# A change to a kernel

A Trainium2 kernel in raw Bass. Each change is traced through the code before it is run; then its result is given, and at the end why.

## The inputs

The reference program's inputs, by name, type and shape:

~~~text
x: float32 [3125, 128]
src: int32 [103125]
dst: int32 [103125]
edge_attr_32: float32 [103125, 32]
L0_gnn_Wq: float32 [256, 128]
L0_gnn_bq: float32 [256]
L0_gnn_Wk: float32 [256, 128]
L0_gnn_bk: float32 [256]
L0_gnn_Wv: float32 [256, 128]
L0_gnn_bv: float32 [256]
L0_gnn_We: float32 [256, 32]
L0_gnn_Wskip: float32 [128, 128]
L0_gnn_bskip: float32 [128]
L0_gnn_ln1_g: float32 [128]
L0_gnn_ln1_b: float32 [128]
L0_gnn_W1: float32 [256, 128]
L0_gnn_b1: float32 [256]
L0_gnn_W2: float32 [128, 256]
L0_gnn_b2: float32 [128]
L0_gnn_ln2_g: float32 [128]
L0_gnn_ln2_b: float32 [128]
L1_gnn_W0: float32 [128, 256]
L1_gnn_as0: float32 [4, 64]
L1_gnn_ad0: float32 [4, 64]
L1_gnn_b0: float32 [256]
L1_gnn_W1: float32 [256, 256]
L1_gnn_as1: float32 [4, 64]
L1_gnn_ad1: float32 [4, 64]
L1_gnn_b1: float32 [256]
L1_gnn_W2: float32 [256, 128]
L1_gnn_as2: float32 [4, 32]
L1_gnn_ad2: float32 [4, 32]
L1_gnn_b2: float32 [128]
L2_gnn_base_w_src: float32 [128, 128]
L2_gnn_spline_w_src: float32 [128, 128, 11]
L2_gnn_base_w_dst: float32 [128, 128]
L2_gnn_spline_w_dst: float32 [128, 128, 11]
L2_gnn_double_attn: float32 [1, 4, 32]
L2_gnn_bias: float32 [128]
L2_gnn_prelu_a: float32 []
L3_gnn_Wq: float32 [4, 128, 32]
L3_gnn_Wk: float32 [4, 128, 32]
L3_gnn_Wv: float32 [4, 128, 32]
~~~

## The kernel

This version passes the check below. Parts that the changes do not touch are left out, as marked.

~~~python
from contextlib import ExitStack
import numpy as np
import concourse.bass as bass
from concourse import mybir
F32 = mybir.dt.float32
I32 = mybir.dt.int32
BF16 = mybir.dt.bfloat16
ALU = mybir.AluOpType
ACT = mybir.ActivationFunctionType
X = mybir.AxisListType.X
P = 128
N = 3125
E = 103125
EROWS = -(-E // P)
NB = -(-N // P)
NP_ = NB * P
NO_NODE = 8191
G = 5
NG = NB // G
NEG = -1e30
LOW = -1e38
NEG_SLOPE = 0.2
# ... lines 23 to 38 stand in the diff
        self.nc = nc
        self.keep = ExitStack()
        self.gather_sems = {n: self.keep.enter_context(nc.semaphore(n))
                            for n in ["row_in", "edges_in"] + [f"got{b}" for b in range(SLOTS)]}
# ... lines 43 to 46 left out
class Phase:
# ... lines 48 to 57 left out
    def sb(self, name, shape, dt=F32):
        return self.stack.enter_context(self.nc.sbuf_tensor(f"{self.name}_{name}", shape, dt))
    def ps(self, name, shape, dt=F32):
        return self.stack.enter_context(self.nc.psum_tensor(f"{self.name}_{name}", shape, dt))
# ... lines 62 to 71 left out
        self.eng, self.sem, self.steps, self.k, self.base, self.first = eng, sem, steps, 0, 0, steps is None
# ... lines 73 to 84 left out
    def link(self, ins):
        self.k += 1
        ins.then_inc(self.sem, 1)
        self.eng.wait_ge(self.sem, self.base + self.k)
# ... lines 89 to 96 left out
def behind(eng, sem, value):
    if not (isinstance(value, int) and value <= 0):
        eng.wait_ge(sem, value)
def bcast(ap, shape, axis):
    return ap.unsqueeze(axis).to_broadcast(shape)
def prepare(c, T, x_in, heads_in, dst_rows, pairs, W, table):
# ... lines 103 to 114 left out
    before = ph.sb("before", [NB, 1])
# ... lines 116 to 122 left out
    S = ph.sb("S", [P, NB + 1])
# ... lines 124 to 135 left out
    e0 = ph.sb("e0", [P, QK])
    e0i = ph.sb("e0i", [P, QK], I32)
    blk128 = ph.sb("blk128", [P, QK])
    gp = ph.sb("gp", [P, QK, HALO, 2], I32)
# ... lines 140 to 147 left out
    meta_row = ph.sb("meta_row", [1, QN, 6])
    firsts = ph.sb("firsts", [1, NCH])
    pt = ph.ps("pt", [P, 8, 512])
    node_in = NodeIn(c, T, ph, pt, W, table)
    d_pen = c.dram("d_pen", [2 * QN, P + 1])
# ... lines 153 to 155 left out
    with nc.Block() as block:
# ... lines 157 to 177 left out
        def _(sp):
            sp.dma_start(heads_i[:], heads_in.partition_broadcast(NB)).then_inc(s("heads_in"), 16)
# ... lines 180 to 185 left out
            sp.dma_start(T.d_rel.rearrange("(k q) e -> q k e", k=QK), rel_b[:]).then_inc(s("rel_out"), 16)
            sp.wait_ge(s("penf"), 1)
            rows = d_pen.rearrange("(k q u) e -> u q k e", k=QK, u=2)
            for u in range(2):
                sp.dma_start(rows[u], penf[:, :, u * P:u * P + P + 1]).then_inc(s("pen_out"), 16)
            sp.wait_ge(s("meta"), 6)
            sp.dma_start(d_meta.rearrange("(k q) o -> q k o", k=QK), meta[:]).then_inc(s("meta_out"), 16)
# ... lines 193 to 203 stand in the diff
        @block.tensor
        def _(pe):
            pe.wait_ge(s("masks"), 1)
            pe.wait_ge(s("beginB"), 1)
# ... lines 208 to 220 left out
            pe.wait_ge(s("firsts"), 1)
            pe.wait_ge(s("cols"), 6)
            pe.matmul(pt[:, 5, 0:NCH], T.ones[:], firsts[:], start=True, stop=True).then_inc(s("firsts_ps"), 1)
# ... lines 224 to 226 left out
        def _(v):
# ... lines 228 to 239 left out
            by_head = lambda ap: ap[0:4 * ROW, 0:4 * ROW].rearrange("p (h t) -> p h t", h=4)
# ... lines 241 to 272 left out
            v.tensor_copy(e0i[:], e0[:]).then_inc(s("e0i"), 1)
# ... lines 274 to 276 left out
            v.nop(nofuse=True).then_inc(s("meta"), 1)
# ... lines 278 to 287 left out
            v.tensor_copy(srcf[:], gp[:, :, 1:GE + 1, 0]).then_inc(s("srcf"), 1)
            ch.link(v.tensor_tensor(newf[:], dstf[:, :, 1:GE + 2], dstf[:, :, 0:GE + 1], ALU.not_equal))
            v.tensor_scalar(penf[:], newf[:], LOW, None, ALU.mult).then_inc(s("penf"), 1)
            v.tensor_scalar(later, newf[:, :, 0:GE], 0.0, NEG, ALU.is_equal, ALU.mult).then_inc(s("later"), 1)
            v.wait_ge(s("penf"), 1)
            for u in range(2):
                v.tensor_reduce(meta[:, :, 2 + u], penf[:, :, u * P:u * P + P], X, ALU.min).then_inc(s("meta"), 1)
                v.tensor_reduce(meta[:, :, 4 + u], penf[:, :, u * P + 1:u * P + P + 1], X, ALU.min
                                ).then_inc(s("meta"), 1)
            for n, tab in enumerate((T.rel, T.src, T.flag)):
                for u in range(2):
                    v.wait_ge(s("cols_ps"), 2 * n + u + 1)
# ... lines 300 to 313 stand in the diff
                node_in.vector(v, in_ch, i)
        @block.scalar
        def _(a):
# ... lines 317 to 320 left out
def message_pass(c, T, name, kind, H, C, W, F, table, nd, acc, attr=None, att=None, ring=None, own_to=None):
# ... lines 322 to 324 left out
    gat, conv, dot, gatv2 = [kind == k for k in ("gat", "conv", "dot", "gatv2")]
    HT = H * ROW
    kept = ring
    ring = ph.sb("ring", [P, RING, CT, W]) if kept is None else kept.rearrange("p (r t) w -> p r t w", r=RING)
    rel_row = ph.sb("rel_row", [P, 4, GC // 4, 2 * P], BF16)
    OHB = 2 if conv else 4
    ohT = ph.sb("ohT", [P, OHB, 2, P], BF16 if gat else F32)
    oh = ph.sb("oh", [P, 4, 2, P])
    offT = ph.sb("offT", [P, 2, 2 * P], BF16)
    EXB, SCB = {"gat": (2, 4), "conv": (2, 3), "dot": (3, 3), "gatv2": (3, 3)}[kind]
    ixb = ph.sb("ixb", [P, RING, CT], I32)
    lg = ph.sb("lg", [P, RING if conv else 1, HT])
    shrink = ph.sb("shrink", [P, H])
    ex_ps = ph.ps("ex_ps", [P, 4 if conv else EXB, 512])
    sc_ps = ph.ps("sc_ps", [P, SCB, 512])
    mx_ps = ph.ps("mx_ps", [P, 512])
    if not conv:
        off = ph.sb("off", [P, 2, 2, P], BF16)
    if gatv2:
        z = ph.sb("z", [P, 2, 2, F])
        raw = ph.sb("raw", [P, H * CT])
        inval = ph.sb("inval", [P, CT])
        top1 = ph.sb("top1", [P, 1])
# ... lines 348 to 350 left out
    else:
        low = ph.sb("low", [P, HT])
        shrink_log = ph.sb("shrink_log", [P, H])
        fwd, bwd, whole = [ph.sb(n, [HT, P]) for n in ("fwd", "bwd", "whole")]
# ... lines 355 to 358 left out
        pen = ph.sb("pen", [HT, P + 1])
        V_T, ROWS, INTO, WHOLE, DELTA = 0, P, 352, 360, 480
        row_of = lambda d: mx_ps[0:1, ROWS + d * HT:ROWS + (d + 1) * HT]
    by_head = lambda ap: ap.rearrange("p (h t) -> p h t", h=H)
    tiles_of = lambda ap: by_head(ap)[:, :, 0:CT]
    if gat:
        ex_sum = ph.sb("ex_sum", [P, CT, 8])
        sums = ph.sb("sums", [P, HT])
        leaky = ph.sb("leaky", [P, HT])
        own = ph.sb("own", [P, HT])
        low_own = ph.sb("low_own", [P, HT])
    if not gatv2:
        p_sb = ph.sb("p_sb", [P, RING, HT])
    if dot:
        spare = T.flag[:]
        prod = spare[:, 0:4 * P].rearrange("p (b u f) -> p b u f", b=2, u=2)
        raw = spare[:, 4 * P:4 * P + HT]
# ... lines 376 to 392 stand in the diff
                        width = P if conv else W
# ... lines 394 to 465 stand in the diff
                    behind(v, s("logits"), 2 * n)
                    for u in range(2):
                        t = 2 * g + u
# ... lines 469 to 486 stand in the diff
                            behind(v, s("by_v"), i)
                        v.wait_ge(s("prod"), n + 1)
# ... lines 489 to 502 stand in the diff
                        v.scalar_tensor_tensor(val[:, :, :, 0:C], val[:, :, :, 0:C], 0.0,
                                               bcast(att[:].rearrange("p (h c) -> p h c", h=H), [P, 2, H, C], 1),
                                               ALU.max, ALU.mult).then_inc(s("bent"), 1)
                    if at == 2:
# ... lines 507 to 509 left out
                        v.tensor_reduce(raw[:, 2 * g * H:(2 * g + 2) * H].rearrange("p (u h) -> p u h", u=2), val, X, ALU.add
                                        ).then_inc(s("logits"), 1)
            def messages(i, r, g):
                if conv:
                    return
                if g == 0:
                    v.wait_ge(s("p"), (2 if gat else 1) * (i + 1))
                rows = ring[:, r, 2 * g:2 * g + 2, :]
                if gatv2:
                    rows = rows.rearrange("p u (h c) -> p u h c", h=H)
                    val = rows[:, :, :, 0:C]
                    v.tensor_tensor(val, val, rows[:, :, :, C:].to_broadcast([P, 2, H, C]), ALU.mult
                                    ).then_inc(s("msg"), 1)
                    return
                val = rows[:, :, W - F:].rearrange("p u (h c) -> p u h c", h=H)[:, :, :, 0:C + 1]
# ... lines 525 to 574 stand in the diff
                    v.wait_ge(s("passes"), 2 * ch + 2)
                    v.nop(nofuse=True)
                    v.tensor_tensor_scan(fwd[:], pen[:, 0:P], v_T, LOW, ALU.add, ALU.max).then_inc(s("ends"), 1)
                    v.tensor_tensor_scan(bwd[:, ::-1], pen[:, 1:P + 1][:, ::-1], v_T[:, ::-1], LOW, ALU.add, ALU.max
# ... lines 579 to 586 left out
                if at == 5:
# ... lines 588 to 593 left out
                    v.tensor_tensor(whole[:], fwd[:], bwd[:], ALU.max).then_inc(s("whole"), 1)
                if at == 7:
# ... lines 596 to 598 left out
                    if gat:
                        v.tensor_tensor(low_own[:], own[:], maxima, ALU.subtract).then_inc(s("low"), 1)
# ... lines 601 to 603 left out
                if at == 9:
                    v.wait_ge(s("delta_all"), ch + 1)
                    v.nop(nofuse=True)
                    coming = lg[0:1, (r + 1) % RING if conv else 0, :]
                    v.tensor_copy(by_head(coming)[:, :, CT + 1], by_head(runs[:, 0, 0:HT])[:, :, CT])
                    v.tensor_scalar(shrink_log[:], mx_ps[:, DELTA:DELTA + H], 0.0, T.chosen[:, bass.ds(ch, 1)],
                                    ALU.min, ALU.mult).then_inc(s("shrink_log"), 1)
# ... lines 611 to 623 stand in the diff
                    mc.link(v.tensor_tensor(most[:, 1:2], most[:, 0:1], most[:, 2:3], ALU.max))
                    mc.link(v.tensor_tensor(delta[:, 1:2], most[:, 0:1], most[:, 1:2], ALU.subtract))
                    mc.link(v.tensor_copy(most[:, 0:1], most[:, 1:2]))
                    v.tensor_scalar(delta[:, 0:1], most[:, 1:2], -1.0, None, ALU.mult).then_inc(s("delta"), 1)
                if at == 3:
                    v.wait_ge(s("delta_all"), ch + 1)
                    v.nop(nofuse=True)
# ... lines 631 to 654 stand in the diff
                    if g == 1 and sums_:
                        shrink_sums(i - 2)
            if gat:
                v.memset(leaky[:], LOW)
# ... lines 659 to 661 left out
            v.memset(acc, 0.0).then_inc(s("added"), SCB)
            if conv:
                v.memset(ring[:, :, :, W - 1:W], 1.0)
            if gatv2:
                v.memset(most[:], LOW).then_inc(s("blank"), 1)
            else:
# ... lines 668 to 680 stand in the diff
                pe.nop(nofuse=True)
                if gat:
# ... lines 683 to 718 stand in the diff
                    pe.nop(nofuse=True)
                    pe.transpose(mx_ps[0:HT, V_T:V_T + P], lg[:, r if conv else 0, :], T.ident[:]).then_inc(s("v_T"), 1)
                if at == 2:
# ... lines 722 to 731 left out
                if at == 6:
                    pe.wait_ge(s("whole"), ch + 1)
                    pe.nop(nofuse=True)
                    pe.transpose(mx_ps[:, WHOLE:WHOLE + HT], whole[:], T.ident[0:HT, 0:HT]).then_inc(s("whole_T"), 1)
# ... lines 736 to 740 left out
            def all_maximum(ch, at):
                if at == 0:
                    pe.wait_ge(s("by_v"), ch + 1)
                    pe.nop(nofuse=True)
                    pe.transpose(mx_ps[0:1, 0:P], top1[:], T.ident[:]).then_inc(s("v_T"), 1)
                if at == 2:
                    pe.wait_ge(s("delta"), ch + 1)
# ... lines 748 to 837 stand in the diff
                a.wait_ge(s("shrink_log"), ch + 1)
# ... lines 839 to 847 stand in the diff
                    if maxima and g == 11 and not gatv2:
                        shrinks(i - 1)
            for r in range(RING):
                indices(r, r)
# ... lines 852 to 857 left out
    def __init__(self, c, T, name, acc=None, ph=None, pt=None):
        self.c, self.T, self.nc = c, T, c.nc
# ... lines 860 to 871 left out
    def norm_vector(self, v, ch, i, src, out, tag, relu=False, gain=None, shift=None):
# ... lines 873 to 876 left out
        v.nop(nofuse=True)
# ... lines 878 to 903 left out
        self.T, self.W, self.s, self.pt, self.table = T, W, ph.sem, pt, table
# ... lines 905 to 949 left out
def project_weights(v, s, w, HC, a_src, a_dst, prod, heads=4):
# ... lines 951 to 977 left out
def node_after_conv(c, T, W, acc, table):
    H, C, HC = 2, 160, 256
# ... lines 980 to 1000 left out
    h, hT = sb("h", [P, G, P]), sb("hT", [P, G, P])
    rows = sb("rows", [P, G, 4, 66])
    ab, own8 = sb("ab", [P, NB, 8]), sb("own8", [P, NB, 8])
    prod = sb("prod", [P, 2, 1, HC])
# ... lines 1005 to 1007 left out
    with c.nc.Block() as block:
# ... lines 1009 to 1172 left out
        def _(a):
# ... lines 1174 to 1187 left out
            def take_up(i):
                a.wait_ge(s("up_ps"), i + 1)
                for m in range(2):
                    a.activation(up[:, m, 0:4, :], pt[:, m, :].rearrange("p (g n) -> p g n", g=4), ACT.Identity,
                                 bias=w["b1"][:, m:m + 1])
# ... lines 1193 to 1201 left out
            for k in range(NG + 1):
                if k < NG:
                    take_sums(k)
                if k:
# ... lines 1206 to 1210 left out
                    a.copy(hT[:, 4, :], pt[:, 6, P:2 * P]).then_inc(s("hT"), 1)
                if k < NG:
# ... lines 1213 to 1215 left out
                    a.copy(h1T[:, 4, :], pt[:, 1, 0:P]).then_inc(s("h1T"), 1)
# ... lines 1217 to 1221 left out
def with_self_loop(v, ch, i, acc, own, loop_part, total, rden, H, C):
    grp = acc[:, i * G:(i + 1) * G]
    mine = own[:, i * G:(i + 1) * G, :].rearrange("p g (h c) -> p g h c", h=H)
# ... lines 1225 to 1229 left out
def node_between_gats(c, T, W, name, bias_n, w_n, as_n, ad_n, HC, acc, ring, table):
    H, C = 4, 64
    CO = HC // H
    ph = Phase(c, name)
    s, sb = ph.sem, ph.sb
    pt = ph.ps("pt", [P, 8, 512])
    acc = acc.rearrange("p b (h c) -> p b h c", h=H)
    w = sb("w", [P, 2, HC + 8])
    bias = sb("bias", [P, 2])
# ... lines 1239 to 1253 stand in the diff
    with c.nc.Block() as block:
        @block.sync
        def _(sp):
            sp.dma_start(w[:, :, 0:HC], W[w_n]).then_inc(s("weights_in"), 16)
            for k, t in vecs.items():
                sp.dma_start(t[:], W[vec_of[k]].partition_broadcast(P)).then_inc(s("weights_in"), 16)
            sp.dma_start(bias[:], W[bias_n]).then_inc(s("bias_in"), 16)
            for i in range(NG):
                sp.wait_ge(s("rows"), i + 1)
# ... lines 1263 to 1267 left out
        def _(gp):
            for i in range(NG):
                mine = own[:, blocks(i), :].rearrange("p g (h c) -> p g h c", h=H)
# ... lines 1271 to 1275 left out
        def _(v):
            ch = Chain(v, s("dve"))
            ch.begin(0)
            def divided(i):
                here = total[:, i % 2]
# ... lines 1281 to 1357 left out
def node_kan(c, T, W, acc, own, table, att):
    H, C = 4, 32
    HC = H * (C + 1)
# ... lines 1361 to 1370 left out
    total = sb("total", [P, G, H, C + 1])
# ... lines 1372 to 1376 left out
    hT, ex = sb("hT", [P, G * P]), sb("ex", [P, G * P])
# ... lines 1378 to 1382 left out
    rows = sb("rows", [P, G, HC])
# ... lines 1384 to 1555 left out
def node_after_kan(c, T, W, acc, table):
    H, C = 4, 32
# ... lines 1558 to 1560 left out
    bias = d.sb("bias", [P, P])
# ... lines 1562 to 1569 left out
    hT = d.sb("hT", [P, G, P])
    rows = d.sb("rows", [P, G, P + H * (C + 1)])
    val = rows[:, :, P:].rearrange("p g (h c) -> p g h c", h=H)
# ... lines 1573 to 1633 left out
def node_out(c, T, acc, out):
    H, C = 4, 32
# ... lines 1636 to 1664 left out
    T = Tables()
    T.ident = c.sb("ident", [P, P])
    T.ones = c.sb("ones", [1, P])
    T.iota = c.sb("iota", [P, P])
    T.turn = c.sb("turn", [4 * ROW, 4 * ROW])
    T.pid = c.sb("pid", [P, 1])
    T.one = c.sb("one", [P, 1])
    T.xs = c.sb("xs", [P, NB, P])
    T.hs = c.sb("hs", [P, NB, P])
    T.src = c.sb("src", [P, 2 * QN], I32)
    T.rel = c.sb("rel", [P, 2 * QN])
    T.flag = c.sb("flag", [P, 2 * QN])
    T.blk = c.sb("blk", [1, QN], I32)
    T.e0 = c.sb("e0", [1, QN], I32)
    T.chosen = c.sb("chosen", [P, NCH])
    T.pen = c.sb("pen", [4 * ROW, NCH + 1, P + 1])
    T.pent = c.sb("pent", [1, NCH + 1, 2, ROW])
    T.nd24 = c.sb("nd24", [P, NB, 24], BF16)
    T.d_rel = c.dram("d_rel", [QN, GE], BF16)
    tab = {w: c.dram(f"tab{w}", [NP_, w]) for w in (128, 264, 136, 132, 260)}
    sums = ExitStack()
    acc = c.sb("acc322", [P, NB, 322], stack=sums)
    nodes = ExitStack()
    T.nd322 = c.sb("nd322", [P, NB, 322], stack=nodes)
# ... lines 1689 to 1696 left out
    for n, after in (("gat0", ("mid0", "L1_b0", "L1_W1", "L1_as1", "L1_ad1", 256)),
                     ("gat1", ("mid1", "L1_b1", "L1_W2", "L1_as2", "L1_ad2", 128))):
# ... lines 1699 to 1702 left out
    spare = acc[:, NB * 136:].rearrange("p (b f) -> p b f", f=136)
    message_pass(c, T, "gat2", "gat", 4, 32, 136, 136, tab[136], T.nd24[:], sums_of(136), own_to=spare)
    T.nd = c.sb("nd", [P, NB, 132])
# ... lines 1706 to 1713 left out
    src, dst = a["src"], a["dst"]
# ... lines 1715 to 1763 left out
~~~

## The check

Each version is built for the chip and then run in the instruction-level simulator with its race detector on. The run must end, and the outputs must be finite and agree with the reference within bounds. A version can fail by a data race, a semaphore race, a deadlock, NaN or inf, wrong values, a read of memory that it has not written, or a refusal by the build. The simulator fills memory that was never written with NaN and refuses most reads of bytes that still belong to an earlier tile.

## Change 1, to the kernel above

~~~diff
--- before.py
+++ after.py
@@ -23,16 +23,22 @@
 GE = 2 * P
 CT = 24
 GC = CT // 2
-NCH = 36
-NGR = NCH * GC
+NGR = (E + NB * (GE - 1)) // GE
+SIZES = [GC] * 34 + [7, 6, 6]
+NCH = len(SIZES)
+BASE = [sum(SIZES[:k]) for k in range(NCH + 1)]
+SHORT = [k for k in range(NCH) if SIZES[k] < GC]
+FULL = SHORT[0]
+RG = 3
 QK = 4
 QN = QK * P
 RING = 3
+OWN_AT = NCH % RING * CT
 SLOTS = RING * GC
 HALO = GE + 2
 EPAIRS = E + 1 + GE + 2
 ROW = CT + 2
-assert NGR >= (E + NB * (GE - 1)) // GE and QN >= NGR + 2 and NCH % RING == 0 and GC % 4 == 0
+assert BASE[NCH] == NGR and QN >= NGR + 2 and SHORT == list(range(FULL, NCH)) and SIZES == sorted(SIZES)[::-1]
 assert NB % G == 0
 class Ctx:
     def __init__(self, nc):
@@ -193,11 +199,14 @@
             sp.wait_ge(s("pen_out"), 32)
             sp.wait_ge(s("pen_blank"), 1)
             for h in range(4):
-                sp.dma_start(T.pen[h * ROW:h * ROW + CT, 0:NCH, :],
-                             d_pen[0:NCH * CT, :].rearrange("(c t) e -> t c e", t=CT)).then_inc(s("pen_in"), 16)
+                sp.dma_start(T.pen[h * ROW:h * ROW + CT, 0:FULL, :],
+                             d_pen[0:FULL * CT, :].rearrange("(c t) e -> t c e", t=CT)).then_inc(s("pen_in"), 16)
+                for k in SHORT:
+                    sp.dma_start(T.pen[h * ROW:h * ROW + 2 * SIZES[k], k, :],
+                                 d_pen[2 * BASE[k]:2 * BASE[k + 1], :]).then_inc(s("pen_in"), 16)
             sp.wait_ge(s("meta_out"), 16)
             sp.dma_start(meta_row[:], d_meta.rearrange("q o -> (q o)").unsqueeze(0)).then_inc(s("meta_in"), 16)
-            sp.wait_ge(s("pen_in"), 64)
+            sp.wait_ge(s("pen_in"), 64 * (1 + len(SHORT)))
             sp.wait_ge(s("meta_in"), 16)
             sp.wait_ge(s("rel_out"), 16)
             sp.wait_ge(s("x_in"), 32)
@@ -300,14 +309,22 @@
                     v.tensor_copy(cols(tab[:], u), pt[:, 5 + (2 * n + u) % 3, :]).then_inc(s("cols"), 1)
             node_in.vector(v, in_ch, 1)
             v.wait_ge(s("cols"), 6)
-            v.tensor_copy(firsts[:], T.rel[0:1, 0:NCH * CT].rearrange("p (c t) -> p c t", t=CT)[:, :, 0]
+            for k in SHORT:
+                v.tensor_copy(firsts[:, k:k + 1], T.rel[0:1, 2 * BASE[k]:2 * BASE[k] + 1])
+            v.tensor_copy(firsts[:, 0:FULL], T.rel[0:1, 0:FULL * CT].rearrange("p (c t) -> p c t", t=CT)[:, :, 0]
                           ).then_inc(s("firsts"), 1)
             v.wait_ge(s("meta_in"), 16)
             v.tensor_copy(T.blk[:], meta_row[:, :, 0])
             v.tensor_copy(T.e0[:], meta_row[:, :, 1])
-            per_tile = meta_row[:, 0:NGR, :].rearrange("p (c g) o -> p c g o", g=GC)
-            v.tensor_copy(T.pent[:, 0:NCH, 0, 1:CT + 1].rearrange("p c (g u) -> p c g u", u=2), per_tile[:, :, :, 2:4])
-            v.tensor_copy(T.pent[:, 0:NCH, 1, 0:CT].rearrange("p c (g u) -> p c g u", u=2), per_tile[:, :, :, 4:6])
+            for d in range(2):
+                at = 1 - d
+                whole = meta_row[:, 0:BASE[FULL], 2 + 2 * d:4 + 2 * d].rearrange("p (c g) o -> p c g o", g=GC)
+                v.tensor_copy(T.pent[:, 0:FULL, d, at:CT + at].rearrange("p c (g u) -> p c g u", u=2), whole)
+                for k in SHORT:
+                    n = 2 * SIZES[k]
+                    v.tensor_copy(T.pent[:, k, d, at:n + at].rearrange("p (g u) -> p g u", u=2),
+                                  meta_row[:, BASE[k]:BASE[k + 1], 2 + 2 * d:4 + 2 * d])
+                    v.memset(T.pent[:, k, d, n + at:CT + at], 0.0)
             v.wait_ge(s("firsts_ps"), 1)
             v.tensor_scalar(T.chosen[:], pt[:, 5, 0:NCH], T.pid[:], None, ALU.is_equal).then_inc(s("chosen"), 1)
             for i in range(2, NG):
@@ -376,17 +393,19 @@
     if conv:
         junk = ph.sb("junk", [P, 2, H, W])
         msgs = ph.sb("msgs", [P, 2, 2, F])
-    READY = SLOTS
+    tiles_in = lambda ap, ct: by_head(ap)[:, :, 0:ct]
     def steps(eng, step):
         for i in range(NCH + 2):
             step(i, i % RING, i // RING, i < NCH, 0 < i <= NCH, i > 1, i > 2)
     with nc.Block() as block:
         @block.gpsimd
         def _(gp):
-            def chunk(ch, r):
+            for ch in range(NCH):
+                r = ch % RING
                 gp.wait_ge(s("ix"), ch + 1)
-                for g in range(GC):
-                    gp.wait_ge(s("scat"), ch * GC + g + 1)
+                for g in range(SIZES[ch]):
+                    if ch >= RING:
+                        gp.wait_ge(s("scat"), BASE[ch - RING] + g + 1)
                     gp.nop(nofuse=True)
                     for u in range(2):
                         t = 2 * g + u
@@ -394,72 +413,63 @@
                         gp.indirect_dma_start(out=ring[:, r, t, 0:width], out_offset=None, in_=table[:, :],
                                               in_offset=bass.IndirectOffsetOnAxis(ap=ixb[:, r, t:t + 1], axis=0)
                                               ).then_inc(s(f"got{r * GC + g}"), 16)
-            for r in range(RING):
-                chunk(r, r)
-            with gp.Fori(1, NCH // RING) as j:
-                for r in range(RING):
-                    chunk(j * RING + r, r)
         @block.sync
         def _(sp):
-            def landed(use, r):
-                for g in range(GC):
-                    sp.wait_ge(s(f"got{r * GC + g}"), 32 * use + 32)
+            def landed(ch):
+                for g in range(SIZES[ch]):
+                    sp.wait_ge(s(f"got{ch % RING * GC + g}"), 32 * (ch // RING) + 32)
                 sp.nop(nofuse=True).then_inc(s("chunk_in"), 1)
-            def chunk(j, r):
-                ch = j * RING + r
-                if gat and r:
-                    landed(j, r - 1)
-                elif gat and not isinstance(j, int):
-                    landed(j - 1, RING - 1)
-                for g in range(GC):
-                    if g % (GC // 4) == 0:
-                        b = g // (GC // 4)
-                        behind(sp, s("ohT"), ch * GC + g - GC + GC // 4)
-                        sp.dma_start(rel_row[:, b].rearrange("p g e -> p (g e)"),
-                                     T.d_rel[bass.ds(ch * GC + g, GC // 4), :].rearrange("g e -> (g e)")
-                                     .partition_broadcast(P)).then_inc(s(f"rel_in{b}"), 16)
-                    if conv:
-                        n = (j * RING + r) * GC + g
-                        first = sp.value_load(T.e0[0:1, bass.ds(n, 1)], min_val=0, max_val=E)
-                        sp.wait_ge(s("scat"), n + 1)
-                        sp.dma_start(ring[:, r, 2 * g:2 * g + 2, P:P + 32],
-                                     attr[bass.ds(first, GE), :].rearrange("(u p) f -> p u f", p=P)
-                                     ).then_inc(s(f"attr_in{r * GC + g}"), 16)
+            def numbers(k):
+                behind(sp, s("ohT"), RG * (k - 3))
+                sp.dma_start(rel_row[:, k % 4].rearrange("p g e -> p (g e)"),
+                             T.d_rel[RG * k:RG * (k + 1), :].rearrange("g e -> (g e)").partition_broadcast(P)
+                             ).then_inc(s(f"rel_in{k % 4}"), 16)
+            def attributes(ch, r, g):
+                n = BASE[ch] + g
+                first = sp.value_load(T.e0[0:1, bass.ds(n, 1)], min_val=0, max_val=E)
+                if ch >= RING:
+                    sp.wait_ge(s("scat"), BASE[ch - RING] + g + 1)
+                sp.dma_start(ring[:, r, 2 * g:2 * g + 2, P:P + 32],
+                             attr[bass.ds(first, GE), :].rearrange("(u p) f -> p u f", p=P)
+                             ).then_inc(s(f"attr_in{r * GC + g}"), 16)
             def own_rows(i, to):
                 sp.dma_start(to[:, i * G:(i + 1) * G, :], rows_of(table, i)).then_inc(s("own_in"), 16)
-            for r in range(RING):
-                chunk(0, r)
-            if own_to is not None:
-                for i in range(NG):
-                    own_rows(i, own_to)
-            with sp.Fori(1, NCH // RING) as j:
-                for r in range(RING):
-                    chunk(j, r)
+            for ch in range(NCH):
+                for g in range(SIZES[ch]):
+                    if (BASE[ch] + g) % RG == 0:
+                        numbers((BASE[ch] + g) // RG)
+                    if conv:
+                        attributes(ch, ch % RING, g)
+                if gat and ch:
+                    landed(ch - 1)
+                if ch == RING and own_to is not None:
+                    for i in range(NG):
+                        own_rows(i, own_to)
             if gat:
-                landed(NCH // RING - 1, RING - 1)
+                landed(NCH - 1)
             if kept is not None:
                 for i in range(NG):
-                    last = (i + 1) * G - 1
-                    sp.wait_ge(s("scat"), READY + (NCH - RING + last // CT + 1) * GC)
-                    own_rows(i, kept)
+                    sp.wait_ge(s("scat"), BASE[NCH - RING + ((i + 1) * G - 1) // CT + 1])
+                    own_rows(i, kept[:, OWN_AT:])
             if gat:
                 sp.wait_ge(s("own_in"), 16 * NG)
             for b in range(4):
-                sp.wait_ge(s(f"rel_in{b}"), 16 * NCH)
+                sp.wait_ge(s(f"rel_in{b}"), 16 * len(range(b, -(-NGR // RG), 4)))
             if conv:
                 for b in range(SLOTS):
-                    sp.wait_ge(s(f"attr_in{b}"), 16 * (NCH // RING))
+                    uses = [ch for ch in range(b // GC, NCH, RING) if SIZES[ch] > b % GC]
+                    sp.wait_ge(s(f"attr_in{b}"), 16 * len(uses))
         @block.vector
         def _(v):
             mc = Chain(v, s("dve_max"), {"gat": 5, "dot": 2, "conv": 2, "gatv2": 6}[kind])
             def one_hot(i, g):
-                m = i * GC + g
+                m = BASE[i] + g
                 for u in range(2):
-                    last = v.tensor_scalar(oh[:, g % 4, u, :], T.iota[:], T.rel[:, bass.ds(m * 2 + u, 1)], None,
+                    last = v.tensor_scalar(oh[:, m % 4, u, :], T.iota[:], T.rel[:, bass.ds(m * 2 + u, 1)], None,
                                            ALU.is_equal)
                 last.then_inc(s("oh"), 1)
             def logits(i, r, g, use, at):
-                n = i * GC + g
+                n = BASE[i] + g
                 if conv and at == 0:
                     v.wait_ge(s(f"got{r * GC + g}"), 32 * use + 32)
                     v.wait_ge(s(f"attr_in{r * GC + g}"), 16 * use + 16)
@@ -469,18 +479,18 @@
                         v.wait_ge(s("ex"), 2 * n + u + 1)
                         for h in range(H):
                             last = v.scalar_tensor_tensor(junk[:, u, h, :], ring[:, r, t, :], 1.0,
-                                                          ex_ps[:, 2 * (g % 2) + u, h * W:(h + 1) * W], ALU.mult, ALU.mult,
+                                                          ex_ps[:, 2 * (n % 2) + u, h * W:(h + 1) * W], ALU.mult, ALU.mult,
                                                           accum_out=lg[:, r, h * ROW + t:h * ROW + t + 1])
                         last.then_inc(s("logits"), 1)
                 if dot:
-                    val = prod[:, g % 2]
+                    val = prod[:, n % 2]
                     if at == 0:
                         v.wait_ge(s(f"got{r * GC + g}"), 32 * use + 32)
                         v.wait_ge(s("ex"), n + 1)
                         behind(v, s("logits"), n - 1)
                         v.nop(nofuse=True)
                         v.tensor_tensor(val, ring[:, r, 2 * g:2 * g + 2, 0:P],
-                                        ex_ps[:, g % EXB, 0:2 * P].rearrange("p (u f) -> p u f", u=2), ALU.mult
+                                        ex_ps[:, n % EXB, 0:2 * P].rearrange("p (u f) -> p u f", u=2), ALU.mult
                                         ).then_inc(s("prod"), 1)
                     if at == 1:
                         if g == 0:
@@ -489,14 +499,14 @@
                         v.tensor_reduce(tiles_of(raw).rearrange("p h t -> p t h")[:, 2 * g:2 * g + 2, :],
                                         val.rearrange("p u (h c) -> p u h c", h=H), X, ALU.add).then_inc(s("logits"), 1)
                 if gatv2:
-                    val = z[:, g % 2].rearrange("p u (h c) -> p u h c", h=H)
+                    val = z[:, n % 2].rearrange("p u (h c) -> p u h c", h=H)
                     if at == 0:
                         v.wait_ge(s(f"got{r * GC + g}"), 32 * use + 32)
                         v.wait_ge(s("ex"), n + 1)
                         behind(v, s("logits"), n - 1)
                         v.nop(nofuse=True)
-                        v.tensor_tensor(z[:, g % 2], ring[:, r, 2 * g:2 * g + 2, :],
-                                        ex_ps[:, g % EXB, 0:2 * F].rearrange("p (u f) -> p u f", u=2), ALU.add
+                        v.tensor_tensor(z[:, n % 2], ring[:, r, 2 * g:2 * g + 2, :],
+                                        ex_ps[:, n % EXB, 0:2 * F].rearrange("p (u f) -> p u f", u=2), ALU.add
                                         ).then_inc(s("z"), 1)
                     if at == 1:
                         v.wait_ge(s("z"), n + 1)
@@ -525,50 +535,56 @@
                 w = tiles_of(p_sb[:, r, :]).rearrange("p h t -> p t h")[:, 2 * g:2 * g + 2, :]
                 v.tensor_tensor(val, val, bcast(w, [P, 2, H, C + 1], 3), ALU.mult).then_inc(s("msg"), 1)
             def add(i, g):
-                m = i * GC + g
+                m = BASE[i] + g
                 block_of = v.value_load(T.blk[0:1, bass.ds(m, 1)], min_val=0, max_val=NB - 1)
-                v.wait_ge(s("scat"), READY + m + 1)
+                v.wait_ge(s("scat"), m + 1)
                 v.nop(nofuse=True)
                 v.wait_ge(s("added"), m + SCB)
                 here = acc[:, bass.ds(block_of, 1), :].rearrange("p o f -> p (o f)")
-                v.tensor_tensor(here, here, sc_ps[:, g % SCB, 0:F], ALU.add).then_inc(s("added"), 1)
+                v.tensor_tensor(here, here, sc_ps[:, m % SCB, 0:F], ALU.add).then_inc(s("added"), 1)
             def shrink_sums(ch):
                 v.wait_ge(s("shrink"), ch + 1)
                 if gatv2:
-                    v.wait_ge(s("added"), ch * GC + SCB)
+                    v.wait_ge(s("added"), BASE[ch] + SCB)
                     v.tensor_scalar(acc, acc, shrink[:, 0:1], None, ALU.mult).then_inc(s("shrunk"), 1)
                 else:
-                    block_of = v.value_load(T.blk[0:1, bass.ds(ch * GC, 1)], min_val=0, max_val=NB - 1)
+                    block_of = v.value_load(T.blk[0:1, bass.ds(BASE[ch], 1)], min_val=0, max_val=NB - 1)
                     v.nop(nofuse=True)
-                    v.wait_ge(s("added"), ch * GC + SCB)
+                    v.wait_ge(s("added"), BASE[ch] + SCB)
                     here = acc[:, bass.ds(block_of, 1), :].rearrange("p o (h c) -> p (o h) c", h=H)
                     v.tensor_tensor(here, here, bcast(shrink[:], [P, H, F // H], 2), ALU.mult).then_inc(s("shrunk"), 1)
                 v.wait_ge(s("shrunk"), ch + 1)
             def node_maxima(ch, r, at):
                 base = leaky[:] if gat else lg[:, r if conv else 0, :]
                 v_T = mx_ps[0:HT, V_T:V_T + P]
+                ct = 2 * SIZES[ch]
                 if at == -1:
                     mc.begin(ch)
+                    if ct < CT:
+                        for of in [leaky[:], own[:]] if gat else []:
+                            v.memset(by_head(of)[:, :, ct:CT], LOW)
+                        v.memset(by_head(lg[:, r if conv else 0, :])[:, :, ct:CT], LOW).then_inc(s("short"), 1)
+                        v.wait_ge(s("short"), ch - FULL + 1)
                     if gat:
                         v.wait_ge(s("chunk_in"), ch + 1)
-                        v.wait_ge(s("ex"), GC * ch + GC)
+                        v.wait_ge(s("ex"), BASE[ch + 1])
                         v.nop(nofuse=True)
                         mc.link(v.tensor_reduce(ex_sum[:].rearrange("p (b t) k -> p b t k", b=2),
                                                 ex_ps[:, 0:2, 0:12 * CT].rearrange("p b (t k j) -> p b t k j", k=8, j=3),
                                                 X, ALU.add))
-                        a_s = ring[:, r, :, :].rearrange("p t (h c) -> p h t c", h=H)[:, :, :, C + 1]
-                        of = ex_sum[:].rearrange("p t (o h) -> p o h t", o=2)
-                        mc.link(v.tensor_tensor(tiles_of(sums[:]), a_s, of[:, 0], ALU.add))
-                        v.scalar_tensor_tensor(tiles_of(leaky[:]), tiles_of(sums[:]), NEG_SLOPE, tiles_of(sums[:]),
-                                               ALU.mult, ALU.max)
-                        mc.link(v.tensor_tensor(tiles_of(own[:]), of[:, 1],
-                                                bcast(T.flag[:, bass.ds(ch * CT, CT)], [P, H, CT], 1), ALU.add))
-                        v.tensor_tensor(tiles_of(lg[:, 0, :]), tiles_of(leaky[:]), tiles_of(own[:]), ALU.max
+                        a_s = ring[:, r, 0:ct, :].rearrange("p t (h c) -> p h t c", h=H)[:, :, :, C + 1]
+                        of = ex_sum[:, 0:ct, :].rearrange("p t (o h) -> p o h t", o=2)
+                        mc.link(v.tensor_tensor(tiles_in(sums[:], ct), a_s, of[:, 0], ALU.add))
+                        v.scalar_tensor_tensor(tiles_in(leaky[:], ct), tiles_in(sums[:], ct), NEG_SLOPE,
+                                               tiles_in(sums[:], ct), ALU.mult, ALU.max)
+                        mc.link(v.tensor_tensor(tiles_in(own[:], ct), of[:, 1],
+                                                bcast(T.flag[:, bass.ds(2 * BASE[ch], ct)], [P, H, ct], 1), ALU.add))
+                        v.tensor_tensor(tiles_in(lg[:, 0, :], ct), tiles_in(leaky[:], ct), tiles_in(own[:], ct), ALU.max
                                         ).then_inc(s("by_v"), 1)
                     if dot:
-                        v.wait_ge(s("logits"), GC * ch + GC)
+                        v.wait_ge(s("logits"), BASE[ch + 1])
                         v.nop(nofuse=True)
-                        v.scalar_tensor_tensor(tiles_of(lg[:, 0, :]), tiles_of(raw), NEG_SLOPE, tiles_of(raw),
+                        v.scalar_tensor_tensor(tiles_in(lg[:, 0, :], ct), tiles_in(raw, ct), NEG_SLOPE, tiles_in(raw, ct),
                                                ALU.mult, ALU.max).then_inc(s("by_v"), 1)
                 if at == 1:
                     v.wait_ge(s("v_T"), ch + 1)
@@ -611,13 +627,16 @@
             def all_maximum(ch, at):
                 if at == -1:
                     mc.begin(ch)
-                    mc.link(v.tensor_scalar(inval[:], T.rel[:, bass.ds(ch * CT, CT)], P - 0.5, NEG, ALU.is_gt, ALU.mult))
-                    v.wait_ge(s("logits"), GC * ch + GC)
+                    ct = 2 * SIZES[ch]
+                    mc.link(v.tensor_scalar(inval[:, 0:ct], T.rel[:, bass.ds(2 * BASE[ch], ct)], P - 0.5, NEG,
+                                            ALU.is_gt, ALU.mult))
+                    v.wait_ge(s("logits"), BASE[ch + 1])
+                    behind(v, s("p"), ch)
                     v.nop(nofuse=True)
-                    mc.link(v.tensor_tensor(lg[:, 0, 0:H * CT].rearrange("p (t h) -> p t h", h=H),
-                                            raw[:].rearrange("p (t h) -> p t h", h=H),
-                                            bcast(inval[:], [P, CT, H], 2), ALU.add))
-                    v.tensor_reduce(top1[:], lg[:, 0, 0:H * CT], X, ALU.max).then_inc(s("by_v"), 1)
+                    mc.link(v.tensor_tensor(lg[:, 0, 0:H * ct].rearrange("p (t h) -> p t h", h=H),
+                                            raw[:, 0:H * ct].rearrange("p (t h) -> p t h", h=H),
+                                            bcast(inval[:, 0:ct], [P, ct, H], 2), ALU.add))
+                    v.tensor_reduce(top1[:], lg[:, 0, 0:H * ct], X, ALU.max).then_inc(s("by_v"), 1)
                 if at == 1:
                     v.wait_ge(s("v_T"), ch + 1)
                     mc.link(v.tensor_reduce(most[:, 2:3], mx_ps[0:1, 0:P], X, ALU.max))
@@ -631,24 +650,26 @@
                     v.tensor_copy(both[:], mx_ps[:, P:P + 2]).then_inc(s("low"), 1)
             def step(i, r, use, reads, maxima, sums_, before):
                 part = lambda at: all_maximum(i - 1, at) if gatv2 else node_maxima(i - 1, (r - 1) % RING, at)
+                read = SIZES[i] if reads else 0
+                summed = SIZES[i - 2] if sums_ else 0
                 if conv and sums_:
                     one_hot(i - 2, 0)
                 if maxima:
                     part(-1)
                 for g in range(GC):
-                    if conv and sums_ and g + 1 < GC:
+                    if conv and g + 1 < summed:
                         one_hot(i - 2, g + 1)
-                    if reads:
+                    if g < read:
                         logits(i, r, g, use, 0)
-                    if sums_:
+                    if g < summed:
                         messages(i - 2, (r + 1) % RING, g)
-                    if reads:
+                    if g < read:
                         logits(i, r, g, use, 1)
                     if g < 2 and before:
-                        add(i - 3, GC - 2 + g)
-                    if g >= 2 and sums_:
+                        add(i - 3, SIZES[i - 3] - 2 + g)
+                    if 2 <= g < summed:
                         add(i - 2, g - 2)
-                    if reads:
+                    if g < read:
                         logits(i, r, g, use, 2)
                     if maxima:
                         part(g)
@@ -668,13 +689,13 @@
                 v.memset(runs[:], LOW).then_inc(s("blank"), 1)
             v.wait_ge(s("blank"), 1)
             steps(v, step)
-            add(NCH - 1, GC - 2)
-            add(NCH - 1, GC - 1)
+            add(NCH - 1, SIZES[NCH - 1] - 2)
+            add(NCH - 1, SIZES[NCH - 1] - 1)
             v.wait_ge(s("added"), NGR + SCB)
         @block.tensor
         def _(pe):
             def expand(i, r, g, use):
-                n = i * GC + g
+                n = BASE[i] + g
                 block_of = pe.value_load(T.blk[0:1, bass.ds(n, 1)], min_val=0, max_val=NB - 1)
                 mine = nd[:, bass.ds(block_of, 1), :].rearrange("p o w -> p (o w)")
                 pe.wait_ge(s("ohT"), n + 1)
@@ -683,36 +704,38 @@
                     for u in range(2):
                         t = 2 * g + u
                         at = t % 12 * 24
-                        last = pe.matmul(ex_ps[:, t // 12, at:at + 24], ohT[:, g % OHB, u, :], mine, start=True, stop=True)
+                        last = pe.matmul(ex_ps[:, t // 12, at:at + 24], ohT[:, n % OHB, u, :], mine, start=True, stop=True)
                     last.then_inc(s("ex"), 1)
                 if dot or gatv2:
                     behind(pe, s("prod" if dot else "z"), n - EXB + 1)
                     pe.nop(nofuse=True)
                     width = P if dot else F
                     for u in range(2):
-                        last = pe.matmul(ex_ps[:, g % EXB, u * width:(u + 1) * width], ohT[:, g % OHB, u, :],
+                        last = pe.matmul(ex_ps[:, n % EXB, u * width:(u + 1) * width], ohT[:, n % OHB, u, :],
                                          mine[:, 0:width], start=True, stop=True)
                     last.then_inc(s("ex"), 1)
                 if conv:
                     for u in range(2):
                         behind(pe, s("logits"), 2 * n - 3 + u)
                         pe.nop(nofuse=True)
-                        pe.matmul(ex_ps[:, 2 * (g % 2) + u, 0:F], ohT[:, g % OHB, u, :], mine, start=True, stop=True
+                        pe.matmul(ex_ps[:, 2 * (n % 2) + u, 0:F], ohT[:, n % OHB, u, :], mine, start=True, stop=True
                                   ).then_inc(s("ex"), 1)
             def scatter(i, r, g):
-                m = i * GC + g
+                m = BASE[i] + g
                 pe.wait_ge(s("oh"), m + 1)
                 pe.wait_ge(s("msg"), m + 1)
                 pe.wait_ge(s("added"), m + 1)
                 pe.nop(nofuse=True)
                 for u in range(2):
-                    rows = msgs[:, g % 2, u, :] if conv else ring[:, r, 2 * g + u, W - F:W]
-                    last = pe.matmul(sc_ps[:, g % SCB, 0:F], oh[:, g % 4, u, :], rows, start=(u == 0), stop=(u == 1))
+                    rows = msgs[:, m % 2, u, :] if conv else ring[:, r, 2 * g + u, W - F:W]
+                    last = pe.matmul(sc_ps[:, m % SCB, 0:F], oh[:, m % 4, u, :], rows, start=(u == 0), stop=(u == 1))
                 last.then_inc(s("scat"), 1)
             def node_maxima(ch, r, at):
                 if at == 0:
                     if conv:
-                        pe.wait_ge(s("logits"), CT * ch + CT)
+                        pe.wait_ge(s("logits"), 2 * BASE[ch + 1])
+                        if ch >= FULL:
+                            pe.wait_ge(s("short"), ch - FULL + 1)
                     else:
                         pe.wait_ge(s("by_v"), ch + 1)
                     behind(pe, s("shrink_log"), ch)
@@ -748,90 +771,93 @@
                     pe.nop(nofuse=True)
                     pe.matmul(mx_ps[:, P:P + 2], T.ones[:], delta[:], start=True, stop=True).then_inc(s("delta_all"), 1)
             def step(i, r, use, reads, maxima, sums_, before):
+                read = SIZES[i] if reads else 0
+                summed = SIZES[i - 2] if sums_ else 0
                 if reads and not gat:
                     expand(i, r, 0, use)
                 for g in range(GC):
-                    if reads and not gat and g + 1 < GC:
+                    if not gat and g + 1 < read:
                         expand(i, r, g + 1, use)
-                    if sums_:
+                    if g < summed:
                         scatter(i - 2, (r + 1) % RING, g)
                     if maxima:
                         if gatv2:
                             all_maximum(i - 1, g)
                         else:
                             node_maxima(i - 1, (r - 1) % RING, g)
-                    if reads and gat:
+                    if gat and g < read:
                         expand(i, r, g, use)
-            pe.nop(nofuse=True).then_inc(s("scat"), READY)
             steps(pe, step)
         @block.scalar
         def _(a):
             def turned_one_hot(i, g):
-                n = i * GC + g
-                if g % (GC // 4) == 0:
-                    a.wait_ge(s(f"rel_in{g // (GC // 4)}"), 16 * i + 16)
+                n = BASE[i] + g
+                if n % RG == 0:
+                    a.wait_ge(s(f"rel_in{n // RG % 4}"), 16 * (n // RG // 4) + 16)
                 a.nop(nofuse=True)
-                a.activation(offT[:, g % 2, :], rel_row[:, g // (GC // 4), g % (GC // 4), :], ACT.Abs, bias=T.pid[:],
+                a.activation(offT[:, n % 2, :], rel_row[:, n // RG % 4, n % RG, :], ACT.Abs, bias=T.pid[:],
                              scale=-1.0).then_inc(s("offT"), 1)
-            def one_hot(m, g):
+            def one_hot(m):
                 for u in range(2):
-                    last = a.activation(off[:, g % 2, u, :], T.iota[:], ACT.Abs, bias=T.rel[:, bass.ds(m * 2 + u, 1)],
+                    last = a.activation(off[:, m % 2, u, :], T.iota[:], ACT.Abs, bias=T.rel[:, bass.ds(m * 2 + u, 1)],
                                         scale=-1.0)
                 last.then_inc(s("off"), 1)
             def one_hots(i, g, reads, sums_):
-                n, m = i * GC + g, (i - 2) * GC + g
+                n, m = BASE[i] + g if reads else None, BASE[i - 2] + g if sums_ else None
                 if reads:
                     turned_one_hot(i, g)
                 if sums_ and not conv:
-                    one_hot(m, g)
+                    one_hot(m)
                 if reads:
                     a.wait_ge(s("offT"), n + 1)
                     behind(a, s("ex"), (2 if conv else 1) * (n - OHB + 1))
                     a.nop(nofuse=True)
-                    a.activation(ohT[:, g % OHB].rearrange("p u e -> p (u e)"), offT[:, g % 2, :], ACT.Relu, bias=T.one[:],
+                    a.activation(ohT[:, n % OHB].rearrange("p u e -> p (u e)"), offT[:, n % 2, :], ACT.Relu, bias=T.one[:],
                                  scale=-1.0).then_inc(s("ohT"), 1)
                 if sums_ and not conv:
                     a.wait_ge(s("off"), m + 1)
-                    a.wait_ge(s("scat"), READY + m - 3)
+                    behind(a, s("scat"), m - 3)
                     a.nop(nofuse=True)
-                    a.activation(oh[:, g % 4], off[:, g % 2], ACT.Relu, bias=T.one[:], scale=-1.0).then_inc(s("oh"), 1)
+                    a.activation(oh[:, m % 4], off[:, m % 2], ACT.Relu, bias=T.one[:], scale=-1.0).then_inc(s("oh"), 1)
             def messages(i, r, g):
-                m = i * GC + g
+                m = BASE[i] + g
                 if g == 0:
                     a.wait_ge(s("p"), i + 1)
-                a.wait_ge(s("scat"), READY + m - 1)
+                behind(a, s("scat"), m - 1)
                 a.nop(nofuse=True)
                 for u in range(2):
                     t = 2 * g + u
                     for h in range(H):
-                        last = a.activation(msgs[:, g % 2, u, h * W:(h + 1) * W], ring[:, r, t, :], ACT.Copy,
+                        last = a.activation(msgs[:, m % 2, u, h * W:(h + 1) * W], ring[:, r, t, :], ACT.Copy,
                                             scale=p_sb[:, r, h * ROW + t:h * ROW + t + 1])
                 last.then_inc(s("msg"), 1)
             def indices(ch, r):
-                a.copy(ixb[:, r, :], T.src[:, bass.ds(ch * CT, CT)]).then_inc(s("ix"), 1)
+                a.copy(ixb[:, r, 0:2 * SIZES[ch]], T.src[:, bass.ds(2 * BASE[ch], 2 * SIZES[ch])]).then_inc(s("ix"), 1)
             def tile_passes(ch):
                 a.copy(pen[:], T.pen[0:HT, bass.ds(ch, 1), :].rearrange("p o e -> p (o e)")).then_inc(s("passes"), 1)
                 a.copy(passes[:].rearrange("p d (h t) -> p d h t", h=H),
                        T.pent[:, bass.ds(ch, 1), :, :].rearrange("p o d t -> p (o d) t").unsqueeze(2)
                        .to_broadcast([1, 2, H, ROW])).then_inc(s("passes"), 1)
             def weights(ch, r):
+                ct = 2 * SIZES[ch]
                 if gat:
                     a.wait_ge(s("low"), 2 * ch + 1)
                     a.nop(nofuse=True)
-                    q_at = ring[:, r, :, :].rearrange("p t (h c) -> p h t c", h=H)[:, :, :, C + 1]
-                    a.activation(q_at, tiles_of(low_own[:]), ACT.Exp).then_inc(s("p"), 1)
+                    q_at = ring[:, r, 0:ct, :].rearrange("p t (h c) -> p h t c", h=H)[:, :, :, C + 1]
+                    a.activation(q_at, tiles_in(low_own[:], ct), ACT.Exp).then_inc(s("p"), 1)
                     a.wait_ge(s("low"), 2 * ch + 2)
                 else:
                     a.wait_ge(s("low"), ch + 1)
                 a.nop(nofuse=True)
                 if gatv2:
-                    a.activation(ring[:, r, :, :].rearrange("p t (h c) -> p t h c", h=H)[:, :, :, C],
-                                 lg[:, 0, 0:H * CT].rearrange("p (t h) -> p t h", h=H), ACT.Exp,
+                    a.activation(ring[:, r, 0:ct, :].rearrange("p t (h c) -> p t h c", h=H)[:, :, :, C],
+                                 lg[:, 0, 0:H * ct].rearrange("p (t h) -> p t h", h=H), ACT.Exp,
                                  bias=both[:, 0:1]).then_inc(s("p"), 1)
                     a.activation(shrink[:, 0:1], both[:, 1:2], ACT.Exp).then_inc(s("shrink"), 1)
                 else:
                     a.activation(p_sb[:, r, :], low[:], ACT.Exp).then_inc(s("p"), 1)
-                indices(ch + RING, r)
+                if ch + RING < NCH:
+                    indices(ch + RING, r)
                 if not gatv2:
                     tile_passes(ch + 1)
             def shrinks(ch):
@@ -839,9 +865,11 @@
                 a.nop(nofuse=True)
                 a.activation(shrink[:], shrink_log[:], ACT.Exp).then_inc(s("shrink"), 1)
             def step(i, r, use, reads, maxima, sums_, before):
+                read = SIZES[i] if reads else 0
+                summed = SIZES[i - 2] if sums_ else 0
                 for g in range(GC):
-                    one_hots(i, g, reads, sums_)
-                    if conv and sums_:
+                    one_hots(i, g, g < read, g < summed)
+                    if conv and g < summed:
                         messages(i - 2, (r + 1) % RING, g)
                     if maxima and g == (5 if gatv2 else 9):
                         weights(i - 1, (r - 1) % RING)
@@ -1239,15 +1267,13 @@
     vec_of = {"a_src": as_n, "a_dst": ad_n}
     vecs = {k: sb(k, [P, W[n].shape[-1]]) for k, n in vec_of.items()}
     rden = sb("rden", [P, G, H])
-    own, spare = ring[:, 0:NB, :], ring[:, NB:, :].rearrange("p t w -> p (t w)")
-    at = [0]
-    def take(size):
-        at[0] += size
-        return spare[:, at[0] - size:at[0]]
-    total = take(2 * G * H * (C + 1)).rearrange("p (b g h c) -> p b g h c", b=2, g=G, h=H)
-    o = take(2 * G * H * C).rearrange("p (b g f) -> p b g f", b=2, g=G)
-    hT = take(4 * G * P).rearrange("p (b m g n) -> p b m g n", b=2, m=2, g=G)
-    rows = take(2 * G * H * (CO + 2)).rearrange("p (b g h c) -> p b g h c", b=2, g=G, h=H)
+    own = ring[:, OWN_AT:OWN_AT + NB, :]
+    front, back = [ring[:, k, :].rearrange("p t w -> p (t w)") for k in (slice(0, OWN_AT), slice(OWN_AT + NB, RING * CT))]
+    n_total, n_o, n_hT, n_rows = 2 * G * H * (C + 1), 2 * G * H * C, 4 * G * P, 2 * G * H * (CO + 2)
+    total = front[:, 0:n_total].rearrange("p (b g h c) -> p b g h c", b=2, g=G, h=H)
+    o = front[:, n_total:n_total + n_o].rearrange("p (b g f) -> p b g f", b=2, g=G)
+    hT = back[:, 0:n_hT].rearrange("p (b m g n) -> p b m g n", b=2, m=2, g=G)
+    rows = back[:, n_hT:n_hT + n_rows].rearrange("p (b g h c) -> p b g h c", b=2, g=G, h=H)
     ab, own8 = sb("ab", [P, NB, 8]), sb("own8", [P, NB, 8])
     prod = sb("prod", [P, 2, 2, HC])
     blocks = lambda i: slice(i * G, (i + 1) * G)
~~~

### Trace

1. The hunks, in order.
   - Constants: `NGR`, `SIZES`, `BASE`, `SHORT`, `FULL`, `RG`, `OWN_AT`.
   - `prepare`, sync: loads of `T.pen` and the `pen_in` total.
   - `prepare`, vector: `firsts` and `T.pent`.
   - `gpsimd`: gathers unrolled, `READY` dropped from `scat`.
   - `sync`: `numbers`, `attributes`, `landed`, own rows, final waits.
   - `vector`: slots by `n` or `m`, `short`, `ct` slices, new add bounds.
   - `tensor` and `scalar`: the same renumbering.
   - `node_between_gats`: `own`, `front`, `back` inside the ring.

2. Constants. NB = 25, so NGR = (103125 + 25*255)//256 = 109500//256 = 427. SIZES sums to 34*12 + 7 + 6 + 6 = 427, NCH = 37, FULL = 34. BASE[34..37] = 408, 415, 421, 427. QN = 512 ≥ 429. The assert holds, and 427 bounds the sum of per-block ceilings.

3. `T.pen`. Each head has one large DMA and three short ones: 4*4*16 = 256, and the wait is 64*(1+3) = 256. Shapes for k=34 are [14,129] on both sides. Who writes rows 14..23 of chunk 34? The DMAs do not. Sync first waits `pen_blank`, whose writer is left out. The passing code already needs rows CT and CT+1 of each head; those begin at partitions such as 24 and 50, so a whole-tensor blank is the natural reading, but the line is unseen. If the blank is 0 or LOW, the scan on v = LOW gives -1e38, finite either way.

4. `T.pent`. For k=34, d=0: the copy fills 1..14 and the memset 15..24. For d=1: 0..13 and 14..23. The union equals the old range, so no cell is lost. Zero passes let the carry cross the padding to index CT, which `coming` reads. `firsts` takes T.rel[0, 2*BASE[k]], for k=34 column 816. The DVE queue is strict FIFO per the Trainium skill's tensor page, and the increment sits on the last copy.

5. Gathers. Does removing `READY` shift a wait? Before, chunk 3 g=0 waited 37 with 36 preset; now it waits BASE[0]+1 = 1 from zero. `add` waits m+1, ACT waits m-3 and m-1 through `behind`. All shift by 36. The ring slot reused by chunk 36 (r=0) waits for chunk 33's scatter of the same g. `got` counts are 32*(ch//3)+32; because sizes never grow, every g used late was used in all earlier turns. Chunk 36, g=5: 32*13 = 416, thirteen uses. The count is exact.

6. `numbers`. k runs 0..142; the last reads d_rel rows 426..428, inside 512. Slot k%4 was last read by groups up to 3(k-3)-1, and the wait is ohT ≥ 3(k-3). The ACT wait for n=426 is on rel_in2, 16*(142//4+1) = 576; its loads are k=2..142, 36 of them, 576. The final wait for b=3 is 35 loads. They agree.

7. Can sync deadlock now that `numbers` precedes `landed(ch-1)`? In a full chunk, the last k = 4ch+3 needs ohT ≥ 12ch, all in chunk ch-1, whose expansion needs only chunk ch-2 consumed, and `landed(ch-2)` was issued in the trip before. In the short tail, trip 36 asks ohT ≥ 3*139 = 417, which reaches groups 415 and 416 of chunk 35. ACT does those at step 35, g=0 and 1, needing ex ≥ 413 (chunk 34) and scat about 394 (chunk 32). Weights(33) in step 34 need chunk_in 34, given in trip 34; `landed(34)` came in trip 35. The cycle does not close. For conv, n=426 comes after attributes (36,4), which wait scat ≥ 401, reached in step 35 with chunk 35's attributes already issued.

8. Adds. Chunk 34 (7 groups): g=2..6 adds 0..4; the next step adds 5 and 6. Chunk 35: 0..3, then 4 and 5. Chunk 36's last two follow `steps`. The order m is contiguous. `shrink_sums` at g==1 comes after both late adds, so BASE[ch]+SCB is reachable. Scatter needs added ≥ m+1, bank m-SCB; with SCB=3 and a new chunk's g=1, that is the previous chunk's size-2, added at g=0. PE prefetch and V do not block each other.

9. Slots by `m`. conv `oh` has no scat wait of its own: one_hot(g+1) reuses the slot of g-3, and add(g-3) at trip g-1 waited its scatter. At a chunk start one_hot(2) needs the previous size-2, added at g=0. Writers and readers of `ex_ps`, `sc_ps`, `ohT`, `offT`, `off`, `z`, `prod` and `msgs` all use the same modulus.

10. Short maxima. The memset fills tiles ct..CT of lg (and leaky, own) with LOW; `short` rises once per short chunk, 1, 2, 3, and the waits are ch-33. PE waits it for conv; for the others `by_v` follows V's own wait. Is the previous lg still being transposed? V waited v_T for it at `at == 1`. gat's reduction reads all of ex_ps; tiles 14..23 hold chunk 33's products, written and then unused. `low` over the padding is finite, and exp of it is finite and unread. gatv2's new `behind` on p ≥ ch refers to ACT's previous step.

11. Own rows. OWN_AT = 24, so they occupy tiles 24..48. Slot 1 held chunk 34 and slot 2 chunk 35. i=0..3 wait BASE[35] = 415, i=4 (tile 48) waits BASE[36] = 421. Chunk 36 lives in slot 0, untouched. Chunk 31's leftovers in slot 1 were scattered earlier.

12. Node tiles, width 264: front is 24*264 = 6336 against 2600+2560 = 5160; back is 23*264 = 6072 against 2560+2640 = 5200. Both fit and are disjoint from own.

13. Space: T.pen grows by 516 bytes, T.pent by 208, and `firsts` and `chosen` by 4 each. The total cannot be formed from the printed lines.

14. Forecast: no fault is found. The riskiest new access is the own rows written into ring tile 48 while the tail still scatters, closed by the wait on `BASE[NCH - RING + ((i + 1) * G - 1) // CT + 1]`. What remains uncertain is the unseen blank of T.pen and the space. A pass is expected.

Verdict before the run: it passes the check (chance of passing: 77 in 100).

### Result

The version passed the check.

## Why change 1 passed

A near version failed with a data race:

~~~text
RaceCondition: Single-core race (core 0)
WRITE(gatv2_lg) without proper synchronization with prior op READ(gatv2_lg) which is Activation instruction #12390, but this WRITE is only synchronized with Activation instructions through #12388.
Prior Instruction I-177268 : ACT Activation out=[dt.float32@gatv2_ring_set+6368:[[9504, 128], [33, 48]]] in=[dt.float32@gatv2_lg_set:[[104, 128], [1, 48]], dt.float32@gatv2_both_set:[[2, 128], [1, 1]], 1, 0] func=ActivationFunctionType.Exp  update:S[gatv2_p]++1
[cut]
~~~

From that version to this one:

~~~diff
--- before.py
+++ after.py
@@ -632,4 +632,5 @@
                                             ALU.is_gt, ALU.mult))
                     v.wait_ge(s("logits"), BASE[ch + 1])
+                    behind(v, s("p"), ch)
                     v.nop(nofuse=True)
                     mc.link(v.tensor_tensor(lg[:, 0, 0:H * ct].rearrange("p (t h) -> p t h", h=H),
~~~

The change could most easily have broken the reuse of `lg` in gatv2. V rewrites `lg[:, 0, ...]` for chunk ch while ACT's `Exp` may still read chunk ch-1.

With 12 groups, ACT runs `weights` at g == 5 and makes `ohT` for g = 6..11 afterwards. V's wait on `logits` therefore came after the Exp, with no wait naming it. Chunk 36 has 6 groups: at g = 5 `one_hots` stands before `weights`, so `logits` ≥ 427 proves nothing about chunk 35's Exp. Chunk 34, summed in that step, has 7 groups, and its g = 6 add comes only after V's `part(-1)` of the next step.

`behind(v, s("p"), ch)` with ch = 36 waits for the 36th `p`, which is chunk 35's Exp.

The near version lacks only this line. Its message names a WRITE of `gatv2_lg` against ACT #12390, an Exp over 48 columns (4 heads * 12 tiles), with sync only through #12388. Ring offset 6368 = 48*132 + 32 lies in slot 2, which is chunk 35's. The write is then likely chunk 36's `tensor_tensor`. The deciding rule, that a write must be ordered after an earlier engine's read, comes from the message. The pass itself settles nothing about the chip.

The trace in hindsight. The forecast was right. The deciding place is step 10, but it gives the line half a sentence: "gatv2's new `behind` on p ≥ ch refers to ACT's previous step". That is true, yet it never asks why full chunks did without the wait or why 6 groups lose the order. Step 14 ranks the own rows as riskiest; their waits, 415 and 421, recount correctly, but the near run puts the tightest spot at `lg`. Step 3 rested on the left-out writer of `pen_blank`, and step 13 on a space total that cannot be formed. The pass settles both doubts for the check.

To carry over. When a loop with fixed trips gains shorter chunks, find each buffer reuse that was ordered only by later trips of another engine, and check that the shortest chunk still reaches past the reader or that a direct wait covers it.
